# A change to a kernel

A Trainium2 kernel in raw Bass. Each change is traced through the code before it is run; then its result is given, and at the end why.

## The inputs

From the reference program:

~~~python
kernel_name = 'mk_vit_tower_d2_tok_img256_r4_3d72ec'
~~~

The reference program's inputs, by name, type and shape:

~~~text
x: float32 [64, 1, 64, 64]
L0_tok_W: float32 [64, 64]
L0_tok_b: float32 [64]
L0_attn_w_qkv: float32 [64, 192]
L0_attn_b_qkv: float32 [192]
L0_attn_w_proj: float32 [64, 64]
L0_attn_b_proj: float32 [64]
L0_attn_rel_pos_bias: float32 [8, 127]
L0_ffn_W_gat: float32 [64, 16]
L0_ffn_att_src: float32 [4, 4]
L0_ffn_att_dst: float32 [4, 4]
L0_ffn_b_gat: float32 [16]
L0_ffn_ln_gamma: float32 [16]
L0_ffn_ln_beta: float32 [16]
L0_ffn_W1: float32 [4, 64, 128]
L0_ffn_b1: float32 [4, 128]
L0_ffn_W2: float32 [4, 128, 64]
L0_ffn_b2: float32 [4, 64]
L0_ffn_edge_index: int32 [2, 262144]
L1_attn_Wq: float32 [64, 64]
L1_attn_bq: float32 [64]
L1_attn_Wk: float32 [64, 64]
L1_attn_bk: float32 [64]
L1_attn_Wv: float32 [64, 64]
L1_attn_bv: float32 [64]
L1_attn_Wl: float32 [64, 64]
L1_attn_bl: float32 [64]
L1_attn_gamma: float32 [64]
L1_attn_beta: float32 [64]
L1_ffn_gamma: float32 [64]
L1_ffn_beta: float32 [64]
L1_ffn_Wr: float32 [64, 8]
L1_ffn_br: float32 [8]
L1_ffn_W1: float32 [8, 64, 128]
L1_ffn_b1: float32 [8, 128]
L1_ffn_W2: float32 [8, 128, 64]
L1_ffn_b2: float32 [8, 64]
~~~

## The kernel

This version passes the check below. Parts that the changes do not touch are left out, as marked.

~~~python
import itertools
import math
from contextlib import ExitStack
import concourse.bass as bass
from concourse import mybir
F32 = mybir.dt.float32
BF16 = mybir.dt.bfloat16
F16 = mybir.dt.float16
I32 = mybir.dt.int32
ALU = mybir.AluOpType
ACT = mybir.ActivationFunctionType
AX = mybir.AxisListType
P = 128
D = 64
IMG = 64
WIN = 64
M = IMG * WIN
TILES = M // P
HD = 8
NH = D // HD
# ... lines 21 to 24 left out
EC = EDGES // P
EPS = 1e-5
GCH = 8
CCH = 24
# ... lines 29 to 45 left out
    first, last = GCH * j, GCH * j + GCH
# ... lines 47 to 65 left out
def bc(ap, n):
    return ap.unsqueeze(len(ap.shape)).broadcast_to([*ap.shape, n])
def bc_at(ap, axis, n):
    a = ap.unsqueeze(axis)
    return a.broadcast_to([*a.shape[:axis], n, *a.shape[axis + 1:]])
def equal(eng, out, index, values):
    pairs, n = out.shape[1], out.shape[2]
    return eng.tensor_tensor(out, bc_at(index[:, 0:n], 1, pairs),
                             bc_at(values.rearrange("p (c x) -> p c x", x=2), 2, n), ALU.is_equal)
def weighted_by(eng, out, onehot, values):
    return eng.tensor_tensor(out, onehot, bc_at(values.rearrange("p (c x) -> p c x", x=2), 2, out.shape[2]), ALU.mult)
class Memory:
    def __init__(self, nc, ctx):
        self.nc, self.ctx = nc, ctx
    def sb(self, name, shape, dt=F32):
        return self.ctx.enter_context(self.nc.sbuf_tensor(name, shape, dt))
    def ps(self, name, shape, dt=F32):
        return self.ctx.enter_context(self.nc.psum_tensor(name, shape, dt))
    def sem(self, name):
        return self.ctx.enter_context(self.nc.semaphore(name))
class Stage:
    cooling = []
    def __init__(self, mem):
        self.nc, self.ctx, self.signals = mem.nc, ExitStack(), []
        m = Memory(mem.nc, self.ctx)
        self.sb, self.ps = m.sb, m.ps
    def sem(self, name):
        self.signals.append(self.nc.alloc_semaphore(name=name))
        return self.signals[-1]
# ... lines 95 to 109 left out
def allocate_constants(mem, a, k):
# ... lines 111 to 114 left out
    k.relbias = mem.sb("relbias", [P, NH, WIN])
# ... lines 116 to 133 left out
    k.headmask = mem.sb("headmask", [P, 2, NH])
# ... lines 135 to 152 left out
    for x in range(2):
        half = slice(x * D, (x + 1) * D)
        loads += [
            (k.b2_cols[half, :], a["L1_ffn_b2"].rearrange("e d -> d e")),
            (k.affine[half, 0:1], a["L1_ffn_gamma"].rearrange("(p a) -> p a", a=1)),
            (k.affine[half, 1:2], a["L1_ffn_beta"].rearrange("(p a) -> p a", a=1)),
            (k.wr[half, :], a["L1_ffn_Wr"]),
            (k.w1[1][half], a["L1_ffn_W1"].rearrange("e d h -> d e h")),
# ... lines 161 to 175 left out
def tokenize(nc, mem, a, k, h, xT_all, edges, lists, loads):
# ... lines 177 to 181 left out
    pT = [mem.ps(f"patchT_ps{b}", [D, 8, P]) for b in range(2)]
    ph = [mem.ps(f"token_ps{b}", [P, 8, D]) for b in range(2)]
    weight_rows, weight_ps = mem.sb("wtok_rows", [D, D]), mem.ps("wtok_ps", [D, D])
    bias_rows, bias_ps = mem.sb("bias_rows", [WIN, NH, WIN]), mem.ps("bias_ps", [P, NH, WIN])
    reverse = mem.sb("reverse", [WIN, 2, WIN])
    loaded = [mem.sem(f"images_loaded{c}") for c in range(n)]
    weight_loaded, bias_loaded, constants_loaded = (
        mem.sem(f"{x}_loaded") for x in ("wtok", "window_bias", "constants"))
    filled, padded, xT_padded, selected, masked, picked, ones = (
        mem.sem(x) for x in ("constants_filled", "weights_padded", "xT_padded", "constants_selected",
                             "headmask_made", "pick_made", "patch_ones"))
    weight_turned, weight_ready, bias_turned, folds = (
        mem.sem(x) for x in ("wtok_turned", "wtok_ready", "window_bias_turned", "folds_made"))
    cut, turned, copied, mapped, saved = (
        mem.sem(f"patch_{x}") for x in ("cut", "turned", "copied", "mapped", "saved"))
    with nc.Block() as block:
        @block.sync
        def _(sp):
# ... lines 200 to 205 left out
            sp.dma_start(bias_rows[:], bass.AP(a["L0_attn_rel_pos_bias"].tensor, 0,
                                               [[1, WIN], [2 * WIN - 1, NH], [1, WIN]])).then_inc(bias_loaded, 16)
# ... lines 208 to 213 left out
        def _(pool):
            fills = ((k.ident, 0.0), (reverse, 0.0), (k.eps, EPS), (k.headmask, 1.0), (k.lower, 1.0),
# ... lines 216 to 223 left out
            pool.affine_select(reverse[:], reverse[:], [[0, 2], [1, WIN]], ALU.not_equal, 1.0,
                               base=1 - WIN, channel_multiplier=1).then_inc(selected, 1)
            pool.affine_select(k.headmask[:], k.headmask[:], [[-D, 2], [-HD, NH]], ALU.is_ge, 0.0,
# ... lines 227 to 234 left out
            pool.affine_select(k.headmask[:], k.headmask[:], [[D, 2], [HD, NH]], ALU.is_ge, 0.0,
                               base=HD - 1, channel_multiplier=-1).then_inc(masked, 1)
# ... lines 237 to 247 left out
        def _(pe):
# ... lines 249 to 251 left out
            for c in range(n):
# ... lines 253 to 262 left out
                elif c == 0:
                    pe.wait_ge(ones, 2)
# ... lines 265 to 273 left out
        def _(act):
# ... lines 275 to 281 left out
            act.activation(k.relbias[:], bias_ps[:], ACT.Copy)
        @block.vector
        def _(dve):
# ... lines 285 to 293 left out
            for b in range(2):
                dve.memset(xT[b][D:D + 1, :], 1.0).then_inc(ones, 1)
# ... lines 296 to 309 left out
            dve.tensor_copy(k.pick[:].rearrange("r p t (x m) -> r (p t x) m", x=2),
                            bc(k.pick_small[:].rearrange("r p t x -> r (p t x)"), D))
            dve.wait_ge(masked, 1)
            dve.tensor_tensor(k.headmask[:, 0, :], k.headmask[:, 0, :], k.headmask[:, 1, :], ALU.add)
def normalize(nc, mem, k, h, xn, xT, call, projections, weight=None, out=None, affine=None,
# ... lines 315 to 320 left out
    with nc.Block() as block:
        @block.vector
        def _(dve):
            def center(g):
                part = slice(8 * g, 8 * g + 8)
# ... lines 326 to 329 left out
                dve.tensor_tensor(xc[:, part, :], h[:, part, :], bc(s[:, 1, part], D), ALU.subtract)\
                    .then_inc(centered, 1)
            def square_sum(g):
                part = slice(8 * g, 8 * g + 8)
                dve.wait_ge(squared, groups + g + 1)
                dve.tensor_reduce(s[:, 2, part], sq[:, part, :], AX.X, ALU.add).then_inc(summed, 1)
            def invert(g):
                part = slice(8 * g, 8 * g + 8)
                dve.wait_ge(rooted, groups + g + 1)
                dve.reciprocal(s[:, 4, part], s[:, 3, part]).then_inc(inverted, 1)
            def save(c):
# ... lines 341 to 343 left out
                else:
                    dve.tensor_tensor(out[:, 4 * c:4 * c + 4, :].rearrange("p (t a) n -> p a t n", a=2),
                                      pj[c % 2][:, :, 0:2 * N].rearrange("p a (t n) -> p a t n", n=N),
                                      bc_at(bc_at(offset[:], 1, 2), 1, 2), ALU.add).then_inc(saved, 1)
# ... lines 348 to 360 left out
        def _(pool):
            for c in range(n):
                pool.wait_ge(inverted, groups + c // 2 + 1)
                if c > 1:
                    pool.wait_ge(turned, chunks + c - 1)
                part = slice(4 * c, 4 * c + 4)
                pool.tensor_tensor(xs[c % 2][:], xc[:, part, :], bc(s[:, 4, part], D), ALU.mult)\
                    .then_inc(scaled, 1)
        @block.scalar
        def _(act):
            def evacuate(c):
                act.wait_ge(turned, chunks + c + 1)
                x = xT[0:D, c * 512:(c + 1) * 512] if halves is None else halves[:, c * 256:(c + 1) * 256]
                if affine is None:
                    ins = act.activation(x, pT[c % 2][:], ACT.Copy)
                else:
                    ins = act.activation(x, pT[c % 2][:], ACT.Identity, bias=affine[:, 1:2], scale=affine[:, 0:1])
                ins.then_inc(evacuated, 1)
            for g in range(G + 3):
                if g < G:
                    part = slice(8 * g, 8 * g + 8)
                    act.wait_ge(centered, groups + g + 1)
                    act.activation(sq[:, part, :], xc[:, part, :], ACT.Square).then_inc(squared, 1)
                if 0 < g <= G:
                    part = slice(8 * g - 8, 8 * g)
                    act.wait_ge(summed, groups + g)
                    act.activation(s[:, 3, part], s[:, 2, part], ACT.Sqrt, bias=k.eps[:, 0:1], scale=1.0 / D)\
                       .then_inc(rooted, 1)
                if g > 2:
                    evacuate(2 * g - 6)
                    evacuate(2 * g - 5)
        @block.tensor
        def _(pe):
            def project(c):
                pe.wait_ge(evacuated, chunks + c + 1)
                if c > 1:
                    pe.wait_ge(saved, projected + c - 1)
                for t in range(4):
                    if halves is None:
                        tile = slice((4 * c + t) * P, (4 * c + t + 1) * P)
                        ins = pe.matmul(pj[c % 2][:, t, 0:N], xT[:, tile], weight)
                    else:
                        half, x = slice(t % 2 * D, (t % 2 + 1) * D), t // 2
                        ins = pe.matmul(pj[c % 2][:, t % 2, x * N:(x + 1) * N],
                                        halves[half, (2 * c + x) * P:(2 * c + x + 1) * P], weight[half])
                ins.then_inc(mapped, 1)
            for c in range(n):
                pe.wait_ge(scaled, chunks + c + 1)
                if c > 1:
                    pe.wait_ge(evacuated, chunks + c - 1)
                for t in range(4 if halves is None else 2):
                    rows = xs[c % 2][:, t, :] if halves is None else \
                        xs[c % 2][:, 2 * t:2 * t + 2, :].rearrange("p t d -> p (t d)")
                    ins = pe.transpose(pT[c % 2][:, t * P:(t + 1) * P], rows, k.ident[:])
                ins.then_inc(turned, 1)
                if N and c > 0:
                    project(c - 1)
            if N:
# ... lines 419 to 425 stand in the diff
    prT = [mem.sb(f"wa_probsT{b}", [P, NH // 2, P]) for b in range(2)]
    mx = [mem.sb(f"wa_max{b}", [P, NH]) for b in range(2)]
    rs = [mem.sb(f"wa_rsum{b}", [P, NH]) for b in range(2)]
    o = [mem.sb(f"wa_o{b}", [P, D]) for b in range(2)]
# ... lines 430 to 444 stand in the diff
        @block.sync
        def _(sp):
            edges.store_lo(sp)
        @block.gpsimd
        def _(pool):
            def keys(c, b, first):
# ... lines 451 to 458 stand in the diff
                for b in range(2):
                    keys(2 * i + b, b, False)
        @block.tensor
        def _(pe):
            def qkv(c, b, first):
                if c:
                    pe.wait_ge(qk_ready, c)
                    pe.wait_ge(vbd_ready, c)
                pe.sem_inc(k.pe_passed, 1)
                for r in range(2):
                    half = xT[:, c * P + r * WIN:c * P + (r + 1) * WIN]
                    for j in range(2):
                        pe.matmul(qkv_ps[b][r * D:(r + 1) * D, j * WIN:(j + 1) * WIN],
                                  k.wqkv[:, j * D:(j + 1) * D], half)
                for r in range(2):
                    window = xT[:, c * P + r * WIN:c * P + (r + 1) * WIN]
                    for t in range(2):
                        out = qkv_ps[b][t * WIN:(t + 1) * WIN, 2 * D + r * (D // 2):2 * D + (r + 1) * (D // 2)]
                        ins = pe.matmul(out.rearrange("s (g d) -> s g d", d=HD), window,
                                        k.wqkv[:, 2 * D:3 * D].rearrange("k (g t d) -> k t g d", t=2, d=HD)[:, t])
                ins.then_inc(qkv_done, 1)
# ... lines 480 to 491 stand in the diff
                if not first:
                    pe.wait_ge(probsT_ready, c - 1)
                for g in range(NH // 2):
                    ins = pe.transpose(t_ps[b][:, g, :], pr[b][:, 2 * g:2 * g + 2, :], k.ident[:])
                ins.then_inc(probs_turned, 1)
            def values(c, b, first):
                pe.wait_ge(probsT_ready, c + 1)
                pe.wait_ge(vbd_ready, c + 1)
                if not first:
                    pe.wait_ge(added, c - 1)
                for r in range(2):
                    for g in range(NH // 2):
                        ins = pe.matmul(o_ps[b][r * WIN:(r + 1) * WIN, OW * g:OW * (g + 1)],
                                        prT[b][:, g, r * WIN:(r + 1) * WIN], vbd[b][:, r, g])
                ins.then_inc(o_done, 1)
            def turn_out(c, b):
                pe.wait_ge(o_scaled, c + 1)
                pe.sem_inc(k.pe_passed, 1)
                pe.transpose(o_ps[b][0:D, 128:256], o[b][:], k.ident[:]).then_inc(o_turned, 1)
            def project(c, b):
                pe.wait_ge(oT_ready, c + 1)
                pe.matmul(o_ps[b][:, 256:256 + D], oT[b][:], k.wproj[:]).then_inc(proj_done, 1)
            def step(c, b, first=False, start=False, end=False):
                turn(c, b, first)
                if not end:
                    qkv(c + 2, b, False)
                if not start:
                    turn_out(c - 1, 1 - b)
                values(c, b, first)
                if not start:
                    project(c - 1, 1 - b)
                if not end:
                    scores(c + 2, b, False)
                edges.multiply(pe, c, k)
            pe.wait_ge(ones, 6)
            qkv(0, 0, True)
            qkv(1, 1, True)
            scores(0, 0, True)
            scores(1, 1, True)
            step(0, 0, first=True, start=True)
            step(1, 1, first=True)
            for c in range(2, n - 2):
                step(c, c % 2)
            step(n - 2, 0, end=True)
            step(n - 1, 1, end=True)
            turn_out(n - 1, 1)
            project(n - 1, 1)
        @block.scalar
        def _(act):
            act.wait_ge(zeroed, 2)
            def queries(c, b, first):
                act.wait_ge(qkv_done, c + 1)
                if not first:
                    act.wait_ge(scores_done, c - 1)
                act.activation(qk[b][:].rearrange("d j s -> d (j s)"), qkv_ps[b][:, 0:2 * WIN],
                               ACT.Copy).then_inc(qk_ready, 1)
            def values(c, b, first):
                if not first:
                    act.wait_ge(o_done, c - 1)
                v = qkv_ps[b][:, 2 * D:3 * D].rearrange("s (r g d) -> s r g d", r=2, d=HD)
                for t in range(2):
                    half = slice(t * WIN, (t + 1) * WIN)
                    act.activation(vbd[b][half, :, :, t, 0:HD], v[half], ACT.Copy)\
                       .then_inc((v0_ready, vbd_ready)[t], 1)
            def probs(c, b, first):
                act.wait_ge(max_done, c + 1)
                if not first:
                    act.wait_ge(probs_turned, c - 1)
                for h in range(NH):
                    ins = act.activation(pr[b][:, h, :], sc[b][:, h, :], ACT.Exp, bias=mx[b][:, h:h + 1], scale=-1.0)
                ins.then_inc(exp_done, 1)
            def turned(c, b, first):
                act.wait_ge(probs_turned, c + 1)
                if not first:
                    act.wait_ge(o_done, c - 1)
                act.activation(prT[b][:], t_ps[b][:], ACT.Copy).then_inc(probsT_ready, 1)
            def outT(c, b):
                act.wait_ge(o_turned, c + 1)
                act.activation(oT[b][0:D, :], o_ps[b][0:D, 128:256], ACT.Copy).then_inc(oT_ready, 1)
            def step(c, b, first=False, start=False, end=False, last=False):
                turned(c, b, first)
                if not end:
                    queries(c + 2, b, False)
                if not start:
                    outT(c - 1, 1 - b)
                if not last:
                    probs(c + 1, 1 - b, start)
                if not end:
                    values(c + 2, b, False)
            for b in range(2):
                queries(b, b, True)
                values(b, b, True)
            probs(0, 0, True)
            step(0, 0, first=True, start=True)
            step(1, 1, first=True)
            with act.Fori(1, n // 2 - 1) as i:
                for b in range(2):
                    step(2 * i + b, b)
            step(n - 2, 0, end=True)
            step(n - 1, 1, end=True, last=True)
            outT(n - 1, 1)
        @block.vector
        def _(dve):
            def bias(c, b, first):
# ... lines 596 to 602 stand in the diff
            def scale(c, b, first):
                dve.wait_ge(o_done, c + 1)
                out = o_ps[b][:, 0:NH * (HD + 1)].rearrange("q (h d) -> q h d", d=HD + 1)
                dve.reciprocal(rs[b][:], out[:, :, HD]).then_inc(rsum_done, 1)
                dve.wait_ge(rsum_done, c + 1)
                if not first:
                    dve.wait_ge(o_turned, c - 1)
                dve.tensor_tensor(o[b][:].rearrange("q (h d) -> q h d", d=HD), out[:, :, 0:HD],
                                  bc(rs[b][:], HD), ALU.mult).then_inc(o_scaled, 1)
            def add(c, b):
                dve.wait_ge(proj_done, c + 1)
                dve.tensor_tensor(h[:, bass.ds(c, 1), :].rearrange("p a d -> p (a d)"),
                                  h[:, bass.ds(c, 1), :].rearrange("p a d -> p (a d)"),
# ... lines 616 to 621 stand in the diff
                    dve.memset(vbd[b][x * WIN:(x + 1) * WIN, :, :, x, HD:HD + 1], 1.0).then_inc(ones, 1)
                dve.memset(oT[b][D:D + 1, :], 1.0).then_inc(ones, 1)
            for b in range(2):
                bias(b, b, True)
            for c in range(n):
                b = c % 2
                edges.now = c
                for _ in range(3):
                    next(lists, None)
                scale(c, b, c < 2)
                if c > 0:
                    add(c - 1, 1 - b)
                if c + 2 < n:
                    bias(c + 2, b, False)
            add(n - 1, 1)
class EdgeLists:
    def __init__(self, mem, nc):
        self.scratch = mem.sb("edge_scratch", [P, 3 * EC + REST])
        self.src, self.dst = (self.scratch[:, x * EC:x * EC + EC].bitcast(I32) for x in range(2))
        self.room = mem.sb("list_onehots", [P, GCH * P * RING + GCH * RCH * REACH * RING + GCH * RCH * REACH // 2
                                            + 4 * RC], BF16)
        self.keys, self.other = mem.sb("edge_keys", [P, EC]), mem.sb("edge_other", [P, EC])
        self.lasts = self.scratch[:, 2 * EC:3 * EC]
        self.rest = self.scratch[:, 3 * EC:3 * EC + REST]
        self.more, self.eight = mem.sb("edge_more", [P, XC]), mem.sb("edge_eight", [P, 8])
        self.last_found = mem.sb("last_found", [P, LC])
        self.digits = [self.scratch[:, x * LC:x * LC + LC].bitcast(I32) for x in range(2)]
        self.late_digits = [self.room[:].bitcast(F32)[:, 8192 + x * RC:8192 + x * RC + RC].bitcast(I32) for x in range(2)]
        self.last_lo, self.last_hi = mem.sb("last_dst_lo", [P, LC], BF16), mem.sb("last_dst_hi", [P, LC], BF16)
        self.counts, self.before = mem.sb("found_counts", [P, TILES]), mem.sb("found_before", [P, TILES])
        self.low, self.high = mem.sb("reach_low", [P, RC]), mem.sb("reach_high", [P, RC])
        self.lower, self.iota16 = mem.sb("lower_partitions", [P, P]), mem.sb("iota_fp16", [P, P], F16)
        self.iota_rep = mem.sb("iota_fp16_twice", [P, P, 2], F16)
        self.iota_p, self.iota_far = mem.sb("iota_partition", [P, 1]), mem.sb("iota_partition_far", [P, 1])
        self.ones = mem.sb("all_ones", [P, P])
        self.src_index, self.slot_lo = mem.sb("slot_src_index", [P, SC], I32), mem.sb("slot_dst_lo", [P, SC])
        self.near, self.far = (mem.sb(f"slot_{x}_lo", [P, RCHUNKS, SIDE], F16) for x in ("near", "far"))
        self.loT = mem.sb("slot_dst_lo_T", [P, 2, P], BF16)
        self.found = mem.sb("edge_found", [P, RC])
        self.lo_dram = nc.dram_tensor("slot_lo_dram", (SC, P), BF16, kind="Internal").ap()
        self.stat, self.top = mem.sb("edge_stat", [P, 2]), mem.sb("edge_top", [P, 2])
        self.lim = mem.sb("edge_limits", [P, 2], I32)
        self.limits = mem.sb("edge_trips", [P, 2], I32)
        (self.loaded, self.step, self.reduced, self.counted, self.found_more, self.passed, self.filled,
         self.bucketed, self.prefixed, self.move_ready, self.moved, self.decoded, self.turned, self.turned_out,
         self.lo_stored) = (mem.sem("edges_" + x) for x in (
             "loaded", "step", "rest_reduced", "rest_counted", "more_found", "vector_waits_passed", "reach_filled",
             "bucketed", "prefixed", "move_ready", "moved", "decoded", "lo_turned", "lo_turned_out", "lo_stored"))
        self.done = 0
        self.now = -1
    def load(self, sp, edges):
        edges = edges.rearrange("a (p c) -> a p c", p=P)
        sp.dma_start(self.src, edges[0]).then_inc(self.loaded, 16)
        sp.dma_start(self.dst, edges[1]).then_inc(self.loaded, 16)
    def stage(self, mem):
        self.bank = mem.ps("edge_bank", [P, 512])
# ... lines 678 to 683 left out
        row, col = GCH * P, GCH * RCH * REACH
# ... lines 685 to 693 left out
    def constants(self, pool):
        for j in range(FOUND_CHUNKS):
            low, high = reach(j)
            part = slice(GCH * j, GCH * j + GCH)
            pool.memset(self.low[:, part], float(low)).then_inc(self.filled, 1)
            pool.memset(self.high[:, part], float(high)).then_inc(self.filled, 1)
# ... lines 700 to 705 left out
        pool.memset(self.ones[:], 1.0).then_inc(self.filled, 1)
# ... lines 707 to 710 left out
        pool.tensor_copy(self.iota_rep[:], bc(self.iota16[:], 2)).then_inc(self.filled, 1)
# ... lines 712 to 723 left out
    def form(self, dve, k):
# ... lines 725 to 727 left out
        self.after(dve, dve.tensor_scalar(A, self.src, float(M - 1), 1.0, ALU.min, ALU.add))
        self.after(dve, dve.scalar_tensor_tensor(B, self.dst, float(M), A, ALU.mult, ALU.add))
        yield
        self.after(dve, dve.scalar_tensor_tensor(B, self.dst, float(M), B, ALU.is_lt, ALU.mult))
        yield
        self.after(dve, dve.scalar_tensor_tensor(L, A, float(M), B, ALU.is_equal, ALU.mult))
# ... lines 734 to 736 left out
        half, quarter = self.scratch[:, 0:EC // 2], self.scratch[:, EC // 2:EC // 4 * 3]
        self.halve(dve, A, rest[:, 1024:2048], half)
        yield
        self.halve(dve, half, rest[:, 512:1024], quarter)
        self.halve(dve, quarter, rest[:, 256:512], rest[:, 0:256])
        yield
        half = self.scratch[:, EC:EC + EC // 2]
        self.halve(dve, L, rest[:, EC + 512:EC + 1536], half)
        yield
        self.halve(dve, half, rest[:, EC:EC + 512], self.last_found[:, 0:512])
        yield
        pool = rest[:, EC + 1536:EC + 1536 + REAL_POOL]
        at = 0
# ... lines 750 to 773 left out
        for t in range(TILES):
            x, y = columns(t)
            dve.tensor_scalar(self.match[:, t, 0:y - x], bucket[:, x:y], float(t + 1), 0.0, ALU.is_equal, ALU.add,
# ... lines 777 to 812 left out
        for j in range(FOUND_CHUNKS):
# ... lines 814 to 819 left out
            part, iota = slice(GCH * j, GCH * j + GCH), self.iota_rep[:]
# ... lines 821 to 854 left out
        self.split(dve, slice(0, 512), self.digits)
# ... lines 856 to 870 left out
        self.split(dve, slice(512, LC), self.late_digits)
# ... lines 872 to 879 left out
    def multiply(self, pe, c, k):
        slots = self.bank[:, 0:2 * SC].rearrange("p (x c) -> p x c", x=2)
        if c == PREFIX_STEP:
# ... lines 883 to 885 left out
            pe.matmul(before[:, 1::2], self.ones[:], self.counts[:, 0::2], start=False, stop=True,
# ... lines 887 to 912 left out
    def find_more(self, dve):
# ... lines 914 to 916 left out
        self.after(dve, dve.tensor_scalar(lim[:, 1:2], self.top[:, 0:1], float(GX - 1), None, ALU.add))
# ... lines 918 to 931 left out
def graph_router(nc, mem, a, k, hg, edges, lists, xT, ys, gates):
# ... lines 933 to 946 left out
    step = mem.sem("nodes_step")
    src_ready, dst_ready, max_ready, top_ready, table_ready, nobody_ready = (
        mem.sem(x) for x in ("src_rows_ready", "dst_rows_ready", "src_max_ready", "src_top_ready", "dst_table_ready",
                             "nobody_ready"))
    src_stored, last_loaded, dst_stored = (
        mem.sem(x) for x in ("src_rows_stored", "last_row_loaded", "dst_rows_stored"))
    self_shift, last_shift, self_exp, last_exp = (
        mem.sem(x) for x in ("self_shifted", "last_shifted", "self_exp", "last_exp"))
    sview = srow[:, :, W:NSRC]
    dview, mview = drow[:, :, 0:GH], drow[:, :, GH:NDST]
    acc = mem.ps("edge_acc", [P, 2, 512])
# ... lines 958 to 970 left out
    wide, half = P * CCH, D * CCH
    clo = [room[:, b * wide:b * wide + half].rearrange("p (c q x) -> p c q x", c=CCH // 2, x=2) for b in range(2)]
    chi = [room[:, b * wide + half:(b + 1) * wide].rearrange("p (c q x) -> p c q x", c=CCH // 2, x=2)
# ... lines 974 to 994 left out
    both = [loop.ps(f"edge_both{b}", [P, 512]) for b in range(2)]
# ... lines 996 to 1000 left out
    h_ps = [loop.ps(f"moe0_h_ps{b}", [P, 512]) for b in range(2)]
    y_ps = [loop.ps(f"moe0_y_ps{b}", [P, 512]) for b in range(2)]
    (dst_done, dst_taken, added, leaky, shifted, exp_done, weighted, first_part, part_left, second_part, parts_ready,
     summed, taken, finished) = (mem.sem("edge_" + x) for x in (
         "dst_done", "dst_taken", "added", "leaky", "shifted", "exp_done", "weighted", "first_part", "part_left",
         "second_part", "parts_ready", "summed", "taken", "finished"))
    clo_ready, chi_ready, counted, iota_ready, count_grouped = (
        mem.sem("count_" + x) for x in ("lo_ready", "hi_ready", "used", "iota_ready", "grouped"))
    h_done, gelu_done, y_done, y_saved = (mem.sem("moe0_" + x) for x in ("h_done", "gelu_done", "y_done", "y_saved"))
    gathered = [mem.sem(f"edge_gathered{b}") for b in range(3)]
    lo_loaded, lo_matched = [mem.sem(f"edge_lo_loaded{b}") for b in range(2)], mem.sem("edge_lo_matched")
    near_matched, near_ready, far_ready = (mem.sem("edge_" + x) for x in ("near_matched", "near_ready", "far_ready"))
    (more_step, more_keyed, more_src, more_dst, more_shifted, more_exp, more_ready, more_used) = (
        mem.sem("more_" + x) for x in ("step", "keyed", "src_gathered", "dst_gathered", "shifted", "exp", "ready",
# ... lines 1015 to 1020 left out
    with nc.Block() as block:
        @block.vector
        def _(dve):
# ... lines 1024 to 1029 left out
            def chunk(c):
# ... lines 1031 to 1036 left out
                dve.tensor_tensor(ee[b][:, 0], src[:, :, W:NSRC], ad[b][:, :, 0:GH], ALU.add).then_inc(added, 1)
                dve.wait_ge(added, c + 1)
# ... lines 1039 to 1043 left out
                dve.tensor_tensor(val[b][:, :, :, 0:GE], src[:, :, 0:W].rearrange("p c (h e) -> p c h e", e=GE),
                                  bc(val[b][:, :, :, GE], GE), ALU.mult).then_inc(weighted, 1)
# ... lines 1046 to 1073 left out
            def count(c):
# ... lines 1075 to 1077 left out
                part = slice(CCH * c, CCH * c + CCH)
# ... lines 1079 to 1084 left out
            def more(i):
# ... lines 1086 to 1094 left out
                follow(dve.tensor_tensor(xolo[:], bc_at(k.iota_lo[:], 1, GX), bc(xlo[:], P), ALU.is_equal), 5)
                follow(dve.tensor_tensor(xohi[:], bc_at(k.iota_lo[:, 0:TILES], 1, GX), bc(xhi[:], TILES),
# ... lines 1097 to 1104 left out
                follow(dve.tensor_tensor(xval[:, :, :, 0:GE], xgs[:, :, 0:W].rearrange("p c (h e) -> p c h e", e=GE),
                                         bc(xval[:, :, :, GE], GE), ALU.mult), 10)
                dve.tensor_tensor(xspread, bc_at(xval[:].rearrange("p c h e -> p c (h e)"), 2, TILES),
                                  bc(xohi[:], NV), ALU.mult).then_inc(more_ready, 1)
# ... lines 1109 to 1111 left out
            after(dve.tensor_tensor(prod, hg[:], bc_at(k.att_src[:], 1, TILES), ALU.mult))
# ... lines 1113 to 1117 left out
            after(dve.tensor_tensor(prod, hg[:], bc_at(k.att_dst[:], 1, TILES), ALU.mult))
            after(dve.tensor_reduce(dview, prod.rearrange("p t (h e) -> p t h e", e=GE), AX.X, ALU.add))
            dve.wait_ge(top_ready, 1)
            after(dve.tensor_tensor(e[:, 0], dview, bc_at(top[:], 1, TILES), ALU.add))
# ... lines 1122 to 1132 left out
            dve.tensor_copy(iota_twice, bc(iota16[:], 2)).then_inc(iota_ready, 1)
# ... lines 1134 to 1138 left out
            after(dve.tensor_tensor(e[:, 1], dview, bc_at(last[:, W:NSRC], 1, TILES), ALU.add))
# ... lines 1140 to 1142 left out
            after(dve.tensor_tensor(own[:, :, :, 0:GE], hg[:].rearrange("p t (h e) -> p t h e", e=GE),
                                    bc(own[:, :, :, GE], GE), ALU.mult))
            dve.wait_ge(last_exp, 1)
            for hh in range(GH):
                after(dve.tensor_tensor(from_last[:, :, hh, 0:GE], bc_at(last[:, hh * GE:(hh + 1) * GE], 1, TILES),
                                        bc(from_last[:, :, hh, GE], GE), ALU.mult))
# ... lines 1149 to 1256 left out
        def _(pe):
            def fetch(c):
# ... lines 1259 to 1263 left out
                for j in range(RCH):
                    rows, cols = dst_ps[b][:, j].rearrange("p s f -> p (s f)"), slice(j * P, (j + 1) * P)
# ... lines 1266 to 1308 left out
            for c in range(RCHUNKS):
# ... lines 1310 to 1318 left out
                if c == MIDDLE:
                    pe.wait_ge(edges.found_more, 3)
                    trips = pe.value_load(edges.limits[0:1, 1:2], min_val=1, max_val=XC // GX)
                    with pe.Fori(0, trips) as i:
                        pe.wait_ge(more_ready, i + 1)
                        for j in range(GX):
                            rows = xspread[:, j].rearrange("p t v -> p (t v)")
                            for half in range(2):
                                ins = pe.matmul(acc[:, half, 0:HALF], xolo[:, j, :],
                                                rows[:, half * HALF:(half + 1) * HALF], start=False, stop=False,
# ... lines 1329 to 1345 left out
    centered, squared, var_ready, std_ready = (
        mem.sem(f"agg_{x}") for x in ("centered", "squared", "var_ready", "std_ready"))
    fstep = mem.sem("agg_step")
    with nc.Block() as block:
        @block.vector
        def _(dve):
# ... lines 1352 to 1359 left out
            after(dve.tensor_tensor(flat, flat, bc(counts[:], NV), ALU.mult))
# ... lines 1361 to 1363 left out
            for half in range(2):
                part = own[:, half * 16:(half + 1) * 16].rearrange("p t h e -> p (t h e)")
                after(dve.tensor_tensor(part, part, acc[:, half, 0:HALF], ALU.add))
            after(dve.tensor_scalar(rden[:], own[:, :, :, GE], 1e-16, None, ALU.add))
            after(dve.reciprocal(rden[:], rden[:]))
            after(dve.tensor_tensor(agg.rearrange("p t (h e) -> p t h e", e=GE), own[:, :, :, 0:GE],
                                    bc(rden[:], GE), ALU.mult))
            after(dve.tensor_tensor(agg, agg, bc_at(k.b_gat[:], 1, TILES), ALU.add))
            after(dve.tensor_reduce(st[:, 0], agg, AX.X, ALU.add))
            after(dve.tensor_scalar(st[:, 1], st[:, 0], 1.0 / W, None, ALU.mult))
            dve.tensor_tensor(nrm, agg, bc(st[:, 1], W), ALU.subtract).then_inc(centered, 1)
# ... lines 1375 to 1378 left out
            after(dve.tensor_tensor(agg, nrm, bc(st[:, 4], W), ALU.mult))
            after(dve.tensor_tensor(agg, agg, bc_at(k.ln_gamma[:], 1, TILES), ALU.mult))
            after(dve.tensor_tensor(agg, agg, bc_at(k.ln_beta[:], 1, TILES), ALU.add))
# ... lines 1382 to 1390 left out
    with nc.Block() as block:
        @block.vector
        def _(dve):
            top.shift(dve)
            for _ in top.choose(dve, slice(0, TILES)):
# ... lines 1396 to 1399 left out
class TopTwo:
    def __init__(self, mem, lower, E, scores, gates, name):
        self.ahead, self.same = (mem.sb(f"{name}_{x}", [P, TILES, E, E]) for x in ("ahead", "same"))
        self.sel, self.z = (mem.sb(f"{name}_{x}", [P, TILES, E]) for x in ("sel", "z"))
        self.s = mem.sb(f"{name}_top", [P, 3, TILES])
        self.step, self.shifted, self.exp_done = (
            mem.sem(f"{name}_choose_{x}") for x in ("step", "shifted", "exp_done"))
# ... lines 1407 to 1412 left out
    def shift(self, dve):
        self.after(dve, dve.tensor_reduce(self.s[:, 0], self.scores[:], AX.X, ALU.max))
        dve.tensor_tensor(self.z[:], self.scores[:], bc(self.s[:, 0], self.E), ALU.subtract).then_inc(self.shifted, 1)
# ... lines 1416 to 1418 left out
    def choose(self, dve, tiles):
        E, scores, sel = self.E, self.scores[:, tiles], self.sel[:, tiles]
        same, ahead = self.same[:, tiles], self.ahead[:, tiles]
        others, own = bc_at(scores, 2, E), bc(scores, E)
# ... lines 1423 to 1426 left out
        self.after(dve, dve.tensor_tensor(flat, flat, bc_at(low, 1, tiles.stop - tiles.start), ALU.mult))
# ... lines 1428 to 1436 left out
        self.after(dve, dve.tensor_tensor(self.gates[:, tiles], sel, bc(self.s[:, 2, tiles], E), ALU.mult))
        yield
def combine(nc, mem, k, ys, gates, h):
# ... lines 1440 to 1445 left out
    g_ps = [mem.ps(f"gate0_T_ps{b}", [4 * R, P]) for b in range(2)]
    G_ps = [[mem.ps(f"gate0_G_ps{p}{b}", [P, 512]) for b in range(2)] for p in range(2)]
    f_ps = [mem.ps(f"gate0_fold_ps{b}", [P, 4, D]) for b in range(2)]
    split, zeroed, turned, copied, spread, gated, folded, added = (
        mem.sem("combine_" + x) for x in ("split", "zeroed", "turned", "copied", "spread", "gated", "folded", "added"))
    with nc.Block() as block:
        @block.gpsimd
        def _(pool):
            pool.memset(parts[:, :, :, E0:E1], 0.0).then_inc(zeroed, 1)
        @block.vector
        def _(dve):
# ... lines 1457 to 1469 left out
            def add(c):
                dve.wait_ge(folded, c + 1)
                tiles = h[:, 4 * c:4 * c + 4, :]
                dve.tensor_tensor(tiles, tiles, f_ps[c % 2][:], ALU.add).then_inc(added, 1)
# ... lines 1474 to 1491 left out
        def _(pe):
# ... lines 1493 to 1505 left out
            def fold(c):
                pe.wait_ge(gated, 2 * c + 2)
                if c > 1:
                    pe.wait_ge(added, c - 1)
# ... lines 1510 to 1514 left out
            pe.wait_ge(zeroed, 1)
# ... lines 1516 to 1525 left out
def experts(nc, mem, k, x2, logits, gates, h, out):
# ... lines 1527 to 1539 left out
    h_ps = [mem.ps(f"moe1_h_ps{b}", [P, 2, 512]) for b in range(2)]
    y_ps = [mem.ps(f"moe1_y_ps{b}", [P, 512]) for b in range(2)]
    G_ps, small_ps = mem.ps("moe1_G_ps", [P, 512]), mem.ps("moe1_small_ps", [P, 512])
    g_ps, f_ps = small_ps[0:4 * R, 0:2 * P].rearrange("r (s q) -> r s q", s=2), small_ps[:, 2 * P:4 * P]
    (cleared, picked, pick_ready, split, g_turned, gT_ready, spread, G_ready, h_done, gelu_done, y_done, weighted,
     added, folded, summed) = (mem.sem("moe1_" + x) for x in (
         "cleared", "picked", "pick_ready", "split", "g_turned", "gT_ready", "spread", "G_ready", "h_done",
         "gelu_done", "y_done", "weighted", "added", "folded", "summed"))
    stored = mem.sem("output_stored")
    with nc.Block() as block:
        @block.tensor
        def _(pe):
            def hidden(u):
# ... lines 1553 to 1555 left out
                for a in range(2):
                    half = slice(a * D, (a + 1) * D)
                    ins = pe.matmul(h_ps[u % 2][:, a], w1[half, e, :], x2[half, i * 512:(i + 1) * 512])
# ... lines 1559 to 1585 left out
            def fold(v):
                i, s = divmod(v, 2)
                pe.wait_ge(added, E * (i + 1))
# ... lines 1589 to 1612 left out
        def _(act):
# ... lines 1614 to 1631 left out
            act.activation(pick[:].rearrange("r e t (a m) -> r (e t a) m", a=2),
                           bc(pick_small[:].rearrange("r e t a -> r (e t a)"), D), ACT.Copy).then_inc(pick_ready, 1)
# ... lines 1634 to 1645 left out
        def _(dve):
            def weigh(u):
# ... lines 1648 to 1650 left out
                if u > 1:
                    dve.wait_ge(added, u - 1)
# ... lines 1653 to 1658 left out
            def form_gates(i):
                tiles = slice(8 * i, 8 * i + 8)
# ... lines 1661 to 1687 left out
        def _(pool):
# ... lines 1689 to 1694 left out
            for u in range(UNITS):
                i, e = divmod(u, E)
                pool.wait_ge(weighted, u + 1)
                if e == 0:
                    if i > 1:
                        pool.wait_ge(folded, 2 * i - 2)
                    pool.tensor_copy(acc[i % 2][:], tmp[u % 2][:]).then_inc(added, 1)
                else:
                    pool.wait_ge(added, u)
                    pool.tensor_tensor(acc[i % 2][:], acc[i % 2][:], tmp[u % 2][:], ALU.add).then_inc(added, 1)
        @block.sync
        def _(sp):
            tokens = out.rearrange("(t r) s d -> (r s) t d", r=2)
            for i in range(4):
                sp.wait_ge(summed, 2 * i + 2)
                tiles = slice(i * TILES // 4, (i + 1) * TILES // 4)
                sp.dma_start(tokens[:, tiles, :], h[:, tiles, :]).then_inc(stored, 16)
            sp.wait_ge(stored, 64)
def image_attention(nc, mem, k, xT, yT, stats):
    xs = [mem.sb(f"ia_x{b}", [P, 4, 2, WIN]) for b in range(2)]
    qk = [mem.sb(f"ia_qk{b}", [P, 2, 4, WIN]) for b in range(2)]
    v = [mem.sb(f"ia_v{b}", [WIN, 8, D]) for b in range(2)]
    sc = [mem.sb(f"ia_scores{b}", [P, 4, WIN]) for b in range(2)]
    ex = [mem.sb(f"ia_exp{b}", [P, 4, WIN]) for b in range(2)]
    pr = [mem.sb(f"ia_probs{b}", [P, 4, WIN]) for b in range(2)]
    prT = [mem.sb(f"ia_probsT{b}", [WIN, 4, P]) for b in range(2)]
    oT = [mem.sb(f"ia_oT{b}", [P, 512]) for b in range(2)]
    mx, sm, rs = ([mem.sb(f"ia_{x}{b}", [P, 4]) for b in range(2)] for x in ("max", "sum", "rsum"))
    qk_ps = [mem.ps(f"ia_qk_ps{b}", [P, 512]) for b in range(2)]
    v_ps = [mem.ps(f"ia_v_ps{b}", [D, 512]) for b in range(2)]
    s_ps = [mem.ps(f"ia_s_ps{b}", [P, 4, WIN]) for b in range(2)]
    t_ps = [mem.ps(f"ia_t_ps{b}", [WIN, 4, P]) for b in range(2)]
    names = ("x_ready", "qk_done", "v_done", "qk_ready", "v_ready", "scores_done", "max_done", "shifted", "exp_done",
             "sum_done", "rsum_done", "probs_done", "turned", "probsT_ready", "o_done", "oT_ready", "y_done",
             "y_saved", "counted", "ones", "xs_zeroed", "oT_zeroed")
    (x_ready, qk_done, v_done, qk_ready, v_ready, scores_done, max_done, shifted, exp_done, sum_done, rsum_done,
     probs_done, turned, probsT_ready, o_done, oT_ready, y_done, y_saved, counted, ones, xs_zeroed, oT_zeroed) = (
         mem.sem("ia_" + x) for x in names)
# ... lines 1733 to 1743 left out
    with nc.Block() as block:
        @block.gpsimd
        def _(pool):
# ... lines 1747 to 1751 left out
            def normal(c, b, first):
# ... lines 1753 to 1755 left out
                pool.tensor_tensor(pr[b][:], ex[b][:], bc(rs[b][:], WIN), ALU.mult).then_inc(probs_done, 1)
# ... lines 1757 to 1769 left out
        def _(pe):
            def queries(c, b, first):
                pe.wait_ge(x_ready, c + 1)
                if not first:
                    pe.wait_ge(oT_ready, c - 1)
# ... lines 1775 to 1787 left out
            def scores(c, b, first):
# ... lines 1789 to 1792 left out
                for p in range(2):
                    for r in range(2):
                        half = slice(r * D, (r + 1) * D)
                        pe.matmul(s_ps[b][half, p, :], qk[b][half, 0, p, :], qk[b][half, 1, p, :])
            def more_scores(b):
                for p in range(2, 4):
                    for r in range(2):
                        half = slice(r * D, (r + 1) * D)
                        ins = pe.matmul(s_ps[b][half, p, :], qk[b][half, 0, p, :], qk[b][half, 1, p, :])
# ... lines 1802 to 1810 left out
            def values_out(c, b):
# ... lines 1812 to 1814 left out
                for w in range(8):
                    ins = pe.matmul(qk_ps[b][0:D, w * WIN:(w + 1) * WIN], v[b][:, w, :],
                                    prT[b][:, w // 2, w % 2 * WIN:(w % 2 + 1) * WIN])
                ins.then_inc(o_done, 1)
            def project(c, b):
                pe.wait_ge(oT_ready, c + 1)
# ... lines 1821 to 1833 left out
            pe.wait_ge(ones, 2)
# ... lines 1835 to 1842 left out
        def _(act):
            def queries(c, b, first):
# ... lines 1845 to 1847 left out
                act.activation(qk[b][:].rearrange("d j a s -> d (j a s)"), qk_ps[b][:], ACT.Copy)\
                   .then_inc(qk_ready, 1)
            def values_in(c, b, first):
                act.wait_ge(v_done, c + 1)
                if not first:
                    act.wait_ge(o_done, c - 1)
                act.activation(v[b][:].rearrange("s w d -> s (w d)"), v_ps[b][:], ACT.Copy).then_inc(v_ready, 1)
            def exps(c, b, first):
# ... lines 1856 to 1858 left out
                act.activation(ex[b][:], sc[b][:], ACT.Exp, scale=1.0 / D).then_inc(exp_done, 1)
            def turn(c, b, first):
                act.wait_ge(turned, c + 1)
                if not first:
                    act.wait_ge(o_done, c - 1)
                act.activation(prT[b][:], t_ps[b][:], ACT.Copy).then_inc(probsT_ready, 1)
            def output(c, b, first):
                act.wait_ge(o_done, c + 1)
                if not first:
                    act.wait_ge(y_done, c - 1)
                act.activation(oT[b][0:D, :], qk_ps[b][0:D, :], ACT.Copy).then_inc(oT_ready, 1)
# ... lines 1870 to 1884 left out
        def _(dve):
# ... lines 1886 to 1888 left out
            for b in range(2):
                dve.memset(oT[b][D:D + 1, :], 1.0).then_inc(ones, 1)
            def shift(c, b, first):
                dve.wait_ge(scores_done, c + 1)
                dve.tensor_reduce(mx[b][:], s_ps[b][:], AX.X, ALU.max).then_inc(max_done, 1)
# ... lines 1894 to 1896 left out
                dve.tensor_tensor(sc[b][:], s_ps[b][:], bc(mx[b][:], WIN), ALU.subtract).then_inc(shifted, 1)
# ... lines 1898 to 1917 left out
def batch_norm_add(nc, mem, k, xT, yT, stats, h):
# ... lines 1919 to 1922 left out
    t_ps = [mem.ps(f"bn_ps{b}", [P, 4, D]) for b in range(2)]
    step, var_ready, std_ready, scaled, relued, summed, turned, added = (
        mem.sem("bn_" + x) for x in ("step", "var_ready", "std_ready", "scaled", "relued", "summed", "turned", "added"))
    n = 8
    with nc.Block() as block:
        @block.vector
        def _(dve):
# ... lines 1930 to 1945 left out
            def add(c, b):
                dve.wait_ge(turned, c + 1)
                dve.tensor_tensor(h[:, bass.ts(c, 4), :], h[:, bass.ts(c, 4), :], t_ps[b][:], ALU.add)\
                   .then_inc(added, 1)
# ... lines 1950 to 1976 left out
        def _(pe):
            def turn(c, b, first):
                pe.wait_ge(summed, c + 1)
                if not first:
                    pe.wait_ge(added, c - 1)
# ... lines 1982 to 1988 left out
def program(nc, a, out):
    Stage.cooling = []
    with ExitStack() as ctx:
        mem = Memory(nc, ctx)
# ... lines 1993 to 2003 left out
        k.pe_passed, k.pool_passed = mem.sem("tensor_waits_passed"), mem.sem("gpsimd_waits_passed")
        def stage():
            return Stage(mem)
        k.ln_sems = [mem.sem(f"ln_{x}") for x in (
# ... lines 2008 to 2010 left out
        def norm(name, **kw):
            with stage() as m:
                if "halves" in kw:
                    k.ln_pT = [m.ps(f"{name}_pT{b}", [P, 256]) for b in range(2)]
                    k.ln_pj = [m.ps(f"{name}_pj{b}", [P, 2, 512]) for b in range(2)]
                else:
                    k.ln_pT = [m.ps(f"{name}_pT{b}", [D, 512]) for b in range(2)]
                    k.ln_pj = [m.ps(f"{name}_pj{b}", [P, 4, GH * GE]) for b in range(2)]
# ... lines 2019 to 2057 left out
def kernel(**inputs):
# ... lines 2059 to 2067 left out
    out = nc.dram_tensor("out_h", (IMG, WIN, D), F32, kind="ExternalOutput").ap()
    program(nc, args, out)
    return run_bass_kernel_spmd(nc, [arrays], core_ids=[0]).results[0]["out_h"]
~~~

## The check

Each version is built for the chip and then run in the instruction-level simulator with its race detector on. The run must end, and the outputs must be finite and agree with the reference within bounds. A version can fail by a data race, a semaphore race, a deadlock, NaN or inf, wrong values, a read of memory that it has not written, or a refusal by the build. The simulator fills memory that was never written with NaN and refuses most reads of bytes that still belong to an earlier tile. The race detector takes semaphore waits and drains, with what follows from them, as order. Queue order serves between TensorE's matmuls and transposes, except in the row-tile case below; on another engine it does not order a compute instruction's write after an earlier compute instruction's read, whatever the distance. It also counts as data races, when nothing orders them, two engines on one PSUM bank and 32-partition quadrant, reads included; two matmuls from different row tiles of one tiling mode into one bank and quadrant; and two Pool instructions in which different Q7 cores both read or both write the same 16 partitions, the cores being counted from each operand's start partition. A wait on an engine's compute instruction covers its earlier compute instructions. Most reads of SBUF or PSUM bytes last written under another tensor's name are refused, padding included.

## Change 1, to the kernel above

~~~diff
--- before.py
+++ after.py
@@ -419,7 +419,8 @@
                 project(n - 1)
 def window_attention(nc, mem, k, xT, h, edges, lists):
     qk = [mem.sb(f"wa_qk{b}", [P, 2, WIN]) for b in range(2)]
-    kbd = [mem.sb(f"wa_kbd{b}", [P, NH, WIN]) for b in range(2)]
+    kbd = [mem.sb(f"wa_kbd{b}", [P, NH // 2, WIN]) for b in range(2)]
+    mask = mem.sb("wa_headmask", [P, NH // 2])
     vbd = [mem.sb(f"wa_vbd{b}", [P, 2, NH // 2, 2, HD + 1]) for b in range(2)]
     sc = [mem.sb(f"wa_scores{b}", [P, NH, WIN]) for b in range(2)]
     pr = [mem.sb(f"wa_probs{b}", [P, NH, WIN]) for b in range(2)]
@@ -430,15 +431,15 @@
     oT = [mem.sb(f"wa_oT{b}", [D + 1, P]) for b in range(2)]
     qkv_ps = [mem.ps("wa_qkv_ps", [P, 512])] * 2
     edges.stage(mem)
-    s_ps = [mem.ps(f"wa_s_ps{b}", [P, NH, WIN]) for b in range(2)]
+    s_ps = mem.ps("wa_s_ps", [P, 2, 2, NH // 2, WIN])[:, :, 0]
     t_ps = [mem.ps(f"wa_t_ps{b}", [P, NH // 2, P]) for b in range(2)]
     o_ps = [mem.ps(f"wa_o_ps{b}", [P, 512]) for b in range(2)]
     names = ("qkv_done", "qk_ready", "kbd_ready", "v0_ready", "vbd_ready", "scores_done", "biased",
              "max_done", "exp_done", "rsum_done", "probs_turned", "probsT_ready",
-             "o_done", "o_scaled", "o_turned", "oT_ready", "proj_done", "added", "zeroed", "ones")
+             "o_done", "o_scaled", "o_turned", "oT_ready", "proj_done", "added", "zeroed", "ones", "mask_ready")
     (qkv_done, qk_ready, kbd_ready, v0_ready, vbd_ready, scores_done, biased, max_done,
      exp_done, rsum_done, probs_turned, probsT_ready, o_done, o_scaled, o_turned, oT_ready,
-     proj_done, added, zeroed, ones) = (mem.sem("wa_" + x) for x in names)
+     proj_done, added, zeroed, ones, mask_ready) = (mem.sem("wa_" + x) for x in names)
     n = TILES
     OW = 2 * (HD + 1)
     with nc.Block() as block:
@@ -451,8 +452,9 @@
                 pool.wait_ge(qk_ready, c + 1)
                 if not first:
                     pool.wait_ge(scores_done, c - 1)
-                pool.tensor_tensor(kbd[b][:], bc_at(qk[b][:, 1, :], 1, NH),
-                                   bc(k.headmask[:, 0, :], WIN), ALU.mult).then_inc(kbd_ready, 1)
+                pool.tensor_tensor(kbd[b][:], bc_at(qk[b][:, 1, :], 1, NH // 2),
+                                   bc(mask[:], WIN), ALU.mult).then_inc(kbd_ready, 1)
+            pool.wait_ge(mask_ready, 1)
             for b in range(2):
                 keys(b, b, True)
             with pool.Fori(1, n // 2) as i:
@@ -480,12 +482,13 @@
             def scores(c, b, first):
                 pe.wait_ge(qk_ready, c + 1)
                 pe.wait_ge(kbd_ready, c + 1)
-                if not first:
-                    pe.wait_ge(biased, c - 1)
+                if c:
+                    pe.wait_ge(biased, c)
                 pe.sem_inc(k.pe_passed, 1)
-                for r in range(2):
-                    half = slice(r * D, (r + 1) * D)
-                    ins = pe.matmul(s_ps[b][half], qk[b][half, 0, :], kbd[b][half])
+                for g in range(2):
+                    for r in range(2):
+                        dims = slice(r * D + g * D // 2, r * D + (g + 1) * D // 2)
+                        ins = pe.matmul(s_ps[r * WIN:(r + 1) * WIN, g], qk[b][dims, 0, :], kbd[b][dims])
                 ins.then_inc(scores_done, 1)
             def turn(c, b, first):
                 pe.wait_ge(exp_done, c + 1)
@@ -596,7 +599,9 @@
                 dve.wait_ge(scores_done, c + 1)
                 if not first:
                     dve.wait_ge(exp_done, c - 1)
-                dve.scalar_tensor_tensor(sc[b][:], s_ps[b][:], -float(HD) ** -0.5, k.relbias[:], ALU.mult,
+                dve.scalar_tensor_tensor(sc[b][:].rearrange("p (g h) j -> p g (h j)", g=2),
+                                         s_ps.rearrange("p g h j -> p g (h j)"), -float(HD) ** -0.5,
+                                         k.relbias[:].rearrange("p (g h) j -> p g (h j)", g=2), ALU.mult,
                                          ALU.subtract).then_inc(biased, 1)
                 dve.wait_ge(biased, c + 1)
                 dve.tensor_reduce(mx[b][:], sc[b][:], AX.X, ALU.min).then_inc(max_done, 1)
@@ -616,6 +621,8 @@
                                   o_ps[b][:, 256:256 + D], ALU.add).then_inc(added, 1)
             for b in range(2):
                 dve.memset(vbd[b][:], 0.0).then_inc(zeroed, 1)
+            dve.tensor_tensor(mask[:], k.headmask[:, 0, 0:NH // 2], k.headmask[:, 0, NH // 2:NH],
+                              ALU.add).then_inc(mask_ready, 1)
             dve.wait_ge(zeroed, 2)
             for b in range(2):
                 for x in range(2):
~~~

### Trace

1. The hunks, in order.
- `kbd[b]` shrinks to [128, 4, 64]; new SBUF tensor `mask` [128, 4].
- `s_ps`: two one-bank tensors become one tensor [128, 2, 2, 4, 64], viewed at `[:, :, 0]`.
- New semaphore `mask_ready`.
- Pool `keys`: broadcast over 4 heads, multiplies by `mask`; `pool.wait_ge(mask_ready, 1)` before the first call.
- PE `scores`: `biased` wait goes from c-1 to c; four matmuls with K=32 replace two with K=64.
- DVE `bias`: reads `s_ps` and `relbias`, and writes `sc`, as [p, g, (h j)].
- DVE: new `tensor_tensor` that writes `mask`.

2. PSUM space and layout. One partition holds 2·2·4·64 = 1024 fp32 = 4096 B, two banks. The old pair took 2 × 8·64·4 B = 2 × 2048 B, also two banks. The total is qkv 1 + edge_bank 1 + s_ps 2 + t_ps 2 (4·128·4 = 2048 B each) + o_ps 2 = 8 banks, unchanged. The g step is 512 fp32 = 2048 B, so g=0 is columns 0..255 of bank A and g=1 columns 0..255 of bank B. Every tensor here is a whole number of banks, so the alignment holds. Each matmul output is 256 columns inside one bank.

3. Mask values. Does `mask` pick the right head? The first `affine_select` has pattern `[[-D, 2], [-HD, NH]]` (its base is left out); the second keeps `7 - p + 64x + 8h >= 0`. The old use as `bc(k.headmask[:, 0, :], WIN)` fixes the meaning: after the add, `headmask[p, 0, h]` = 1 when (p mod 64)//8 = h. The new `mask[p, h']` = `headmask[p,0,h'] + headmask[p,0,h'+4]` = 1 when ((p mod 64)//8) mod 4 = h'. For p=13: head 1, mask column 1. For p=109: 109 mod 64 = 45, head 5, column 1. Both agree with group g=1, head 4+1.

4. Mask ordering. `headmask[:, 0, :]` is written by DVE in the `tokenize` block, and the `normalize` block lies between with waits among engines. What a block end does is not printed. Pool read the same bytes across engines at this place before, which needed that order already. Both inputs start at partition 0, so the quadrant hang of VectorE does not apply. `mask` is written once, `.then_inc(mask_ready, 1)`, and Pool reads it only after `wait_ge(mask_ready, 1)`. One increment, one wait: no other increment can meet it. Its DVE neighbours are the `vbd` memsets, other bytes; `wait_ge(zeroed, 2)` still counts the two memsets.

5. Pool `keys`. Shapes: out [128,4,64], `bc_at(qk[b][:,1,:],1,4)` [128,4,64], `bc(mask[:],64)` [128,4,64]. All SBUF, all from partition 0, so each Q7 core keeps its own 16 partitions. The overwrite of `kbd[b]` for c waits `scores_done >= c-1`, which is scores(c-2), the last reader of that buffer; for c=31 it needs 30, reached by scores(29).

6. Matmul values. `dims` = r·64 + g·32 .. +32. In issue order:
- (g0,r0): rows 0..31, out partitions 0..63, bank A.
- (g0,r1): rows 64..95, out 64..127, bank A.
- (g1,r0): rows 32..63, out 0..63, bank B.
- (g1,r1): rows 96..127, out 64..127, bank B.
lhsT is [32, 64], rhs [32, 4, 64], out [64, 4, 64]. out[q,h',j] = sum over the 32 dims of q·k·mask, which keeps dims g·32+8h'..+8, head 4g+h'. DVE's "(g h)" order with g=2 puts it at head 4g+h' of `sc` and `relbias`. The values match.

7. Are the operand starts legal? The Trainium skill, "TensorE: Matmul & The Clock Gate", says the row tile comes from the operands' SBUF start partition and the column tile from the PSUM start, at 0/32/64/96, and gives four K=32 row tiles as a measured recipe. Here lhsT and rhs share starts 0, 64, 32, 96; outputs start at 0 or 64. The same page marks XBUS quadrant 3 as unsupported, but in a table of which column group each bus lands on, not of an operand's start partition. Whether the builder accepts row 96 with a 32×64 tile the Trainium skill does not say beyond this.

8. Row tiles and banks inside one call. The Trainium skill, "PSUM — Partial Sum Buffer", says writes from different row tiles of one mode into one bank and quadrant collide. Bank A quadrants 0-1 get only row tile 0; A quadrants 2-3 only tile 64; B 0-1 only tile 32; B 2-3 only tile 96. No bank and quadrant sees two tiles. Across calls the same tile returns to the same place. Each matmul is a single group that overwrites its 256 columns, and all four regions DVE reads are written in each call; the unread halves stay untouched.

9. The single buffer. Is scores(c) held until bias(c-1) has read `s_ps`? `biased` reaches k+1 on completion of the reading instruction of bias(k), so `wait_ge(biased, c)` is exactly that. c=0: no earlier reader. c=1: needs 1, from bias(0), which waits `scores_done >= 1`. c=31: needs 31, from bias(30). In the other direction bias(c) waits `scores_done >= c+1`, and scores(c+1) cannot start until bias(c) ends, so `scores_done` cannot pass c+1 early and PE and DVE never share the banks. The increment sits on the last matmul, and matmuls complete in program order. `if c:` sees Python integers, as the PE loop is a `range`.

10. Deadlock from the tighter wait? Start: DVE runs memsets, mask, then bias(0), bias(1). PE: qkv(0), qkv(1), scores(0) (needs `kbd_ready` 1, behind `mask_ready` and `qk_ready`, both reachable), scores(1) behind bias(0). Step 0: scores(2) needs bias(1), which needs only scores(1). Step 1: scores(3) needs bias(2), issued in DVE trip 0 after scale(0); these need `o_done >= 1` (step 0), `scores_done >= 3` (step 0), `exp_done >= 1`. Middle, step 10: scores(12) needs bias(11), DVE trip 9: scale(9) needs values(9) and turn_out(7), add(8) needs project(8) in step 9, bias(11) needs scores(11) in step 9 and probs(9), already done before turn(9). All lie in steps ≤ 9.

11. The edge-list work. Trip 9 also runs three `next(lists)` first; their waits and most of `multiply` are left out. Any PE work they need is `multiply(c')`. PE now needs DVE trip c-1 during step c, after `multiply(c-1)` has been issued. The same bound is already imposed by `turn_out(c-1)` in step c, which waits `o_scaled >= c`, that is scale(c-1) of trip c-1, after those `next` calls. So the new wait adds only add(c-2) and bias(c+1). Last: step 29, scores(31) needs bias(30) in trip 28, reachable as in step 10.

12. Weighing. Space, values, semaphores and bank use all close. The riskiest new access is the matmul overwrite of the now single `s_ps` against DVE's read, closed by `pe.wait_ge(biased, c)`; next is the row-tile split, closed by the `[P, 2, 2, ...][:, :, 0]` layout that puts each g in its own bank. The remaining doubt is a build refusal of the operand at partition 96, which the printed rules allow. The version is expected to pass.

Verdict before the run: it passes the check (chance of passing: 77 in 100).

### Result

The version passed the check.

## Why change 1 passed

A near version failed with a data race:

~~~text
PsumBankConflict: PSUM bank conflict (core 0): PE WRITE(wa_s_ps0) and the earlier PE WRITE(wa_s_ps0) both use PSUM bank 2, partitions 0-31, and nothing orders them: the earlier instruction is PE instruction #115 and engine PE is only synchronized with PE instructions through #106. PSUM collision: two Tensor Engine matmuls from different row tiles (stationary operands at SBUF partitions 0 and 32, tiling mode 32x64) write the same PSUM bank quadrant (partitions 0-63 and 0-63) without ordering. The PE array runs different row tiles of one tiling mode concurrently; on trn2 this is NRT error 1004 (PSUM_COLLISION) at 4 or more fp32 columns per matmul and silently wrong sums at 1-2 columns.
[cut]
~~~

From that version to this one:

~~~diff
--- before.py
+++ after.py
@@ -432,5 +432,5 @@
     qkv_ps = [mem.ps("wa_qkv_ps", [P, 512])] * 2
     edges.stage(mem)
-    s_ps = [mem.ps(f"wa_s_ps{b}", [P, NH, WIN]) for b in range(2)]
+    s_ps = mem.ps("wa_s_ps", [P, 2, 2, NH // 2, WIN])[:, :, 0]
     t_ps = [mem.ps(f"wa_t_ps{b}", [P, NH // 2, P]) for b in range(2)]
     o_ps = [mem.ps(f"wa_o_ps{b}", [P, 512]) for b in range(2)]
@@ -483,12 +483,11 @@
                 pe.wait_ge(qk_ready, c + 1)
                 pe.wait_ge(kbd_ready, c + 1)
-                if not first:
-                    pe.wait_ge(biased, c - 1)
+                if c:
+                    pe.wait_ge(biased, c)
                 pe.sem_inc(k.pe_passed, 1)
                 for g in range(2):
                     for r in range(2):
                         dims = slice(r * D + g * D // 2, r * D + (g + 1) * D // 2)
-                        heads = slice(g * NH // 2, (g + 1) * NH // 2)
-                        ins = pe.matmul(s_ps[b][r * WIN:(r + 1) * WIN, heads, :], qk[b][dims, 0, :], kbd[b][dims])
+                        ins = pe.matmul(s_ps[r * WIN:(r + 1) * WIN, g], qk[b][dims, 0, :], kbd[b][dims])
                 ins.then_inc(scores_done, 1)
             def turn(c, b, first):
@@ -601,5 +600,7 @@
                 if not first:
                     dve.wait_ge(exp_done, c - 1)
-                dve.scalar_tensor_tensor(sc[b][:], s_ps[b][:], -float(HD) ** -0.5, k.relbias[:], ALU.mult,
+                dve.scalar_tensor_tensor(sc[b][:].rearrange("p (g h) j -> p g (h j)", g=2),
+                                         s_ps.rearrange("p g h j -> p g (h j)"), -float(HD) ** -0.5,
+                                         k.relbias[:].rearrange("p (g h) j -> p g (h j)", g=2), ALU.mult,
                                          ALU.subtract).then_inc(biased, 1)
                 dve.wait_ge(biased, c + 1)
~~~

The weak place is the four K=32 score matmuls, whose operands start at partitions 0, 64, 32 and 96: four row tiles. The Trainium skill, "PSUM — Partial Sum Buffer", states that TensorE writes from different row tiles of one tiling mode into one bank and quadrant collide; the message says the same.

In the near version `s_ps[b]` was one bank (8·64·4 = 2048 B) and `heads` only chose columns. The matmuls g=0, r=0 (rows from 0) and g=1, r=0 (rows from 32) both wrote partitions 0-63 of it, the pair the message names: "SBUF partitions 0 and 32", "partitions 0-63 and 0-63". The passing kernel before the change also used one bank, but its two row tiles, 0 and 64, wrote partitions 0-63 and 64-127, disjoint quadrants.

This version allocates `[P, 2, 2, NH // 2, WIN]` and views `[:, :, 0]`, so g steps 512 fp32 = 2048 B. Each g has its own bank, r picks the quadrants, and each bank and quadrant sees one row tile.

Both banks now serve one chunk, so the double buffer is gone. `pe.wait_ge(biased, c)` holds scores(c) until bias(c-1) has read `s_ps`; the old `c - 1` on this layout would likely race (not run).

The trace in hindsight. Steps 2 and 8 decided it: the 2048 B step of g and the table of row tiles against bank and quadrant, the very fault of the near version. Step 9 closed the single buffer. One sentence of step 3 is false: it says that both examples agree with group g=1, but p=13 lies in rows 0..31, so g=0 and head 1; only p=109 is g=1, head 4+1. The mask columns it gives are right. Steps 3, 4 and 11 rested on left-out lines: the first `affine_select` base, the order given by a block end, and the waits inside `lists` and `multiply`. The result settles, for the build and simulator, that operands at partition 96 are accepted, that the tighter `biased` wait does not deadlock, and that the mask values agree with the reference; it settles nothing about the chip.

To carry over. If the extra banks come from dropping a double buffer, recount the wait that protects the previous reader.
